# A change to a kernel

A Trainium2 kernel in raw Bass. Each change is traced through the code before it is run; then its result is given, and at the end why.

## The inputs

From the reference program:

~~~python
kernel_name = 'mk_seq_preln_d4_jaxref_r8_87b3b8'
~~~

The reference program's inputs, by name, type and shape:

~~~text
L0_attn_x: float32 [1, 2048, 128]
L0_attn_Wq: float32 [128, 128]
L0_attn_bq: float32 [128]
L0_attn_Wk: float32 [128, 128]
L0_attn_bk: float32 [128]
L0_attn_Wv: float32 [128, 128]
L0_attn_bv: float32 [128]
L0_attn_Wo: float32 [128, 128]
L0_attn_bo: float32 [128]
L0_ffn_W1: float32 [512, 128]
L0_ffn_W2: float32 [128, 512]
L0_ffn_ln_g: float32 [128]
L0_ffn_ln_b: float32 [128]
L0_ffn_router_W: float32 [64, 128]
L0_ffn_router_b: float32 [64]
L0_ffn_raw_U: float32 [64, 128]
L0_ffn_raw_V: float32 [64, 128]
L0_ffn_gamma: float32 [1, 1, 128]
L1_attn_Wq: float32 [128, 128]
L1_attn_bq: float32 [128]
L1_attn_Wk: float32 [128, 128]
L1_attn_bk: float32 [128]
L1_attn_Wv: float32 [128, 128]
L1_attn_bv: float32 [128]
L1_attn_Wo: float32 [128, 128]
L1_attn_bo: float32 [128]
L1_ffn_w1: float32 [128, 512]
L1_ffn_b1: float32 [512]
L1_ffn_w2: float32 [512, 128]
L1_ffn_b2: float32 [128]
L2_attn_Wq: float32 [128, 1024]
L2_attn_Wk: float32 [128, 256]
L2_attn_Wv: float32 [128, 256]
L2_attn_Wo: float32 [1024, 128]
L2_ffn_gate_w: float32 [128, 8]
L2_ffn_w1: float32 [8, 128, 512]
L2_ffn_b1: float32 [8, 512]
L2_ffn_w2: float32 [8, 512, 128]
L2_ffn_b2: float32 [8, 128]
L2_ffn_gamma: float32 [128]
L2_ffn_beta: float32 [128]
L3_attn_w_att_val: float32 [16, 8, 8]
L3_attn_wv_w: float32 [128, 128]
L3_attn_wv_b: float32 [128]
L3_attn_out_w: float32 [128, 128]
L3_attn_out_b: float32 [128]
L3_ffn_norm_scale: float32 [128]
L3_ffn_gate_w: float32 [128, 8]
L3_ffn_gate_b: float32 [8]
L3_ffn_mlp1_w: float32 [8, 128, 512]
L3_ffn_mlp1_b: float32 [8, 512]
L3_ffn_mlp2_w: float32 [8, 256, 128]
L3_ffn_mlp2_b: float32 [8, 128]
~~~

## The kernel

This version passes the check below. Parts that the changes do not touch are left out, as marked.

~~~python
from contextlib import ExitStack
import numpy as np
import concourse.bass as bass
from concourse import mybir
ALU = mybir.AluOpType
ACT = mybir.ActivationFunctionType
AX = mybir.AxisListType
F32 = mybir.dt.float32
F16 = mybir.dt.float16
P = 128
S = 2048
H = 16
CW = 512
CH = S // CW
TT = S // P
QK_BOUND = 2.0 ** 10
# ... lines 17 to 22 stand in the diff
    def clear():
        nc.clear_and_free_semaphores(taken)
        nc.all_engine_barrier()
    def sem(n):
        taken.append(nc.alloc_semaphore(f"{name}_{n}"))
        return taken[-1]
    ctx.callback(clear)
    return sem
def after(eng, sem, value):
    if not (isinstance(value, int) and value <= 0):
        eng.wait_ge(sem, value)
def normalise(nc, psum, name, src, dst, mean_w, pick, eps, centre=True, gain=None, shift=None):
    with ExitStack() as ctx:
        def sb(n, shape, dt=F32):
            return ctx.enter_context(nc.sbuf_tensor(f"{name}_{n}", shape, dt))
        sem = stage_semaphores(nc, ctx, name)
        centred = sb("centred", [P, S]) if centre else src
        squares = sb("squares", [P, S])
        spread = sb("spread", [P, CW])
        scale = sb("scale", [P, CW])
        eps_col = sb("eps_col", [P, 1])
        affine = sb("affine", [P, 2])
        affine_in = sem("affine_in")
        eps_set = sem("eps_set")
        mean_ready = sem("mean_ready")
        centred_ready = sem("centred_ready")
        squares_ready = sem("squares_ready")
        var_ready = sem("var_ready")
        spread_ready = sem("spread_ready")
        scale_ready = sem("scale_ready")
        picked = sem("picked")
        unit_ready = sem("unit_ready")
        VAR_BANK = CH
        def half(k):
            return slice(k * CW // 2, (k + 1) * CW // 2)
        block = ctx.enter_context(nc.Block())
        def part(t, c):
            return t[:, c * CW:(c + 1) * CW]
        @block.sync
        def _(sp):
            if gain is not None:
                sp.dma_start(affine[:, 0:1], gain).then_inc(affine_in, 16)
                if shift is not None:
                    sp.dma_start(affine[:, 1:2], shift).then_inc(affine_in, 16)
        @block.tensor
        def _(pe):
# ... lines 69 to 78 left out
            for k in range(2):
                pe.wait_ge(scale_ready, k + 1)
                for c in range(CH):
                    nc.tensor.matmul(psum[:, k * CH + c, 0:CW // 2], pick[:, c * P:(c + 1) * P],
                                     scale[:, half(k)], start=True, stop=True).then_inc(picked, 1)
        @block.scalar
        def _(act):
# ... lines 86 to 91 left out
            nc.scalar.activation(spread[:, :], psum[:, VAR_BANK, :], ACT.Sqrt,
                                 bias=eps_col[:, :]).then_inc(spread_ready, 1)
        @block.vector
        def _(dve):
# ... lines 96 to 102 left out
            for k in range(2):
                nc.vector.reciprocal(scale[:, half(k)], spread[:, half(k)]).then_inc(scale_ready, 1)
# ... lines 105 to 108 left out
            for k in range(2):
                for c in range(CH):
                    at = slice(c * CW + half(k).start, c * CW + half(k).stop)
                    dve.wait_ge(picked, k * CH + (c + 1))
                    if gain is None:
                        nc.vector.tensor_tensor(dst[:, at], centred[:, at], psum[:, k * CH + c, 0:CW // 2],
                                                ALU.mult).then_inc(unit_ready, 1)
                    else:
                        nc.vector.scalar_tensor_tensor(dst[:, at], centred[:, at], affine[:, 0:1],
                                                       psum[:, k * CH + c, 0:CW // 2], ALU.mult, ALU.mult
                                                       ).then_inc(unit_ready, 1)
            if shift is not None:
                for c in range(CH):
                    dve.wait_ge(unit_ready, CH + c + 1)
                    nc.vector.tensor_scalar(part(dst, c), part(dst, c), affine[:, 1:2], None, ALU.add)
def project_narrow(nc, psum, name, xn, mean_w, wq, wk, bq, bk, turned, rope, q_dram, k_dram,
                   preset=None):
    with ExitStack() as ctx:
        def sb(n, shape, dt=F32):
            return ctx.enter_context(nc.sbuf_tensor(f"{name}_{n}", shape, dt))
        sem = stage_semaphores(nc, ctx, name)
# ... lines 130 to 172 left out
        def _(sp):
            for dst, src in loads:
                sp.dma_start(dst, src).then_inc(w_in, 16)
# ... lines 176 to 180 left out
            for n, (i, c) in enumerate(tiles):
                sp.wait_ge(low_ready, n + 1)
                dst = (q_dram, k_dram)[i][:, :, c * CW:(c + 1) * CW]
                sp.dma_start(dst.rearrange("n p w -> p n w"), parts[:, n, :, :]).then_inc(stored, 16)
# ... lines 185 to 200 left out
        def _(act):
# ... lines 202 to 207 left out
            def biased(n):
                act.wait_ge(proj_ready, n + 1)
                nc.scalar.activation(value[:, n, :], psum[:, n % 2, :], ACT.Identity,
                                     bias=b[:, tiles[n][0]:tiles[n][0] + 1]).then_inc(value_ready, 1)
            def high(n):
                act.wait_ge(value_ready, n + 1)
                act.wait_ge(factor_ready, 2)
                nc.scalar.activation(parts[:, n, 0, :], value[:, n, :], ACT.Identity,
                                     scale=factor[:, tiles[n][0]:tiles[n][0] + 1]).then_inc(high_ready, 1)
# ... lines 217 to 221 left out
        def _(dve):
            done = [0]
            def link(ins):
                done[0] += 1
                ins.then_inc(step, 1)
                dve.wait_ge(step, done[0])
            def turn(n):
# ... lines 229 to 232 left out
                nc.vector.scalar_tensor_tensor(by_cos[:, n % 4, :], psum[:, n % 2, :], b[:, i:i + 1], cos[:, at],
                                               ALU.add, ALU.mult)
                nc.vector.scalar_tensor_tensor(by_sin[:, n % 4, :], psum[:, 2 + n % 2, :], b_turned[:, i:i + 1],
                                               sin[:, at], ALU.add, ALU.mult).then_inc(turned_done, 1)
            def low(n):
                i = tiles[n][0]
                dve.wait_ge(high_ready, n + 1)
                nc.vector.scalar_tensor_tensor(parts[:, n, 1, :], value[:, n, :], factor[:, i:i + 1],
                                               parts[:, n, 0, :], ALU.mult, ALU.subtract).then_inc(low_ready, 1)
            dve.wait_ge(rows_in, 32)
            link(nc.vector.tensor_tensor(b_squares[:, :, :], b_row[:, :, :], b_row[:, :, :], ALU.mult))
            dve.wait_ge(norms_ready, 1)
            link(nc.vector.scalar_tensor_tensor(bounds[:, :, :],
                                                psum[:, NORM_BANK, 0:2 * P].rearrange("p (i n) -> p i n", i=2),
                                                float(P * P), b_squares[:, :, :], ALU.mult, ALU.add))
# ... lines 248 to 250 left out
            nc.vector.tensor_tensor(ratio[:, :], unit[:, 0:1], bound[:, 1:2], ALU.mult).then_inc(ratio_ready, 1)
# ... lines 252 to 255 left out
            nc.vector.tensor_scalar(factor[:, :], unit[:, :], HALF_SCALE, None, ALU.mult).then_inc(factor_ready, 2)
# ... lines 257 to 271 left out
        def _(pool):
# ... lines 273 to 278 left out
            if rope is not None:
                for n in range(len(tiles)):
                    pool.wait_ge(turned_done, n + 1)
                    nc.gpsimd.tensor_tensor(value[:, n, :], by_cos[:, n % 4, :], by_sin[:, n % 4, :],
                                            ALU.add).then_inc(value_ready, 1)
def narrow_attention(nc, psum, name, xn, x, ident16, q_all, k_all, v_ext, q_dram, k_dram, wv, wo, bo, bv,
                     inv_dram):
    G = H // 4
# ... lines 287 to 297 left out
    with ExitStack() as ctx:
        def sb(n, shape, dt=F32):
            return ctx.enter_context(nc.sbuf_tensor(f"{name}_{n}", shape, dt))
        sem = stage_semaphores(nc, ctx, name)
# ... lines 302 to 337 left out
        order = [("bias", 0, 0)]
# ... lines 339 to 357 left out
        def _(sp):
            def load(dst_all, src, rows, groups, at, loaded):
                for j in range(4):
                    for r, part in enumerate(rows):
                        n = len(groups)
                        dst = dst_all[32 * j + 8 * r:32 * j + 8 * r + 8, :].rearrange("d (g t) -> d g t", g=G)
                        heads = src[part, :, at].rearrange("(g j d) t -> j d g t", g=G, j=4)[j]
                        sp.dma_start(dst[:, groups[0]:groups[0] + n, at],
# ... lines 366 to 410 left out
        def _(pe):
# ... lines 412 to 460 left out
            nc.tensor.matmul(psum[:, bank(("bias", 0, 0)), 0:1], w_dense[:, :], b_v[:, :],
# ... lines 462 to 497 left out
        def _(act):
            act.wait_ge(w_in, 64)
            act.wait_ge(ring_ready, 1)
            nc.scalar.activation(b_all[:, :], psum[:, bank(("bias", 0, 0)), 0:1], ACT.Identity,
                                 bias=b_o[:, :]).then_inc(ring_taken, 1)
# ... lines 503 to 515 left out
            def add_bias(c, part):
                act.wait_ge(ring_ready, entry["y", c, part] + 1)
                after(act, x_ready, c)
                nc.scalar.activation(y_sb[:, part * YW:(part + 1) * YW], psum[:, bank(("y", c, part)), 0:YW],
                                     ACT.Identity, bias=b_all[:, :]).then_inc(ring_taken, 1)
            copy_rows(0)
            for s in range(STEPS + PV_LAG):
                if s < STEPS:
                    for j in J_ORDER:
# ... lines 525 to 527 left out
                        nc.scalar.activation(probs[:, 4 * (s % SLOTS) + j, :], psum[:, bank(("score", s, j)), :],
                                             ACT.Exp, scale=float(8 ** -0.5) / HALF_SCALE ** 2).then_inc(ring_taken, 1)
# ... lines 530 to 539 left out
        def _(dve):
# ... lines 541 to 546 left out
            def split_max(u):
# ... lines 548 to 553 left out
                nc.vector.tensor_scalar(max_parts[:, 0:16], neg_max[:, :], 1.0 / ROW_UNIT, None,
                                        ALU.mult).then_inc(neg_step, 1)
                dve.wait_ge(neg_step, 2 * u + 2)
                nc.vector.scalar_tensor_tensor(max_parts[:, 16:32], neg_max[:, :], 1.0 / ROW_UNIT,
                                               max_parts[:, 0:16], ALU.mult, ALU.subtract).then_inc(parts_ready, 1)
# ... lines 559 to 572 left out
        def _(pool):
            nc.gpsimd.memset(w_o[:, :, :], 0.0).then_inc(inverse_clear, 1)
            nc.gpsimd.memset(inverse_all[:, :, :], 0.0).then_inc(inverse_clear, 1)
            for c in range(CH):
                pool.wait_ge(inverse_in, 64 * (c + 1))
                for g in range(G):
                    nc.gpsimd.tensor_tensor(o_sb[:, c % 2, g, :], o_sb[:, c % 2, g, :], inverse_all[:, g, :],
                                            ALU.mult).then_inc(scaled, 1)
                pool.wait_ge(ring_taken, entry["y", c, len(Y_STEPS) - 1] + 1)
                at = slice(c * CW, (c + 1) * CW)
                nc.gpsimd.tensor_tensor(x[:, at], x[:, at], y_sb[:, :], ALU.add).then_inc(x_ready, 1)
def project_wide(nc, psum, name, xn, mean_w, wq, wk, rope, q_hi, q_lo, k_hi, k_lo, exp_scale):
# ... lines 585 to 588 left out
    with ExitStack() as ctx:
        def sb(n, shape, dt=F32):
            return ctx.enter_context(nc.sbuf_tensor(f"{name}_{n}", shape, dt))
        sem = stage_semaphores(nc, ctx, name)
# ... lines 593 to 634 left out
        def _(sp):
            for dst, src in loads:
                sp.dma_start(dst, src).then_inc(w_in, 16)
# ... lines 638 to 663 left out
        def _(act):
# ... lines 665 to 667 left out
            nc.scalar.activation(bound[:, :], bound[:, :], ACT.Sqrt, scale=2.0 * P * P).then_inc(root_ready, 1)
# ... lines 669 to 672 left out
        def _(dve):
            done = [0]
            def link(ins):
                done[0] += 1
                ins.then_inc(step, 1)
                dve.wait_ge(step, done[0])
# ... lines 679 to 681 left out
            done[0] = 2
# ... lines 683 to 687 left out
            link(nc.vector.tensor_scalar(factor[:, :], unit[:, :], QK_BOUND, None, ALU.mult))
            link(nc.vector.tensor_tensor(both[:, :], factor[:, 0:1], factor[:, 1:2], ALU.mult))
            link(nc.vector.reciprocal(exp_scale[:, :], both[:, :]))
            link(nc.vector.tensor_scalar(exp_scale[:, :], exp_scale[:, :], 0.125, None, ALU.mult))
            for t in (w, w_turned):
                for k, at in ((0, slice(0, QJ)), (1, slice(QJ, J))):
                    nc.vector.tensor_scalar(t[:, at, :], t[:, at, :], factor[:, k:k + 1], None,
                                            ALU.mult).then_inc(weights_ready, 1)
            dve.wait_ge(tables_in, 32)
            def turn(t):
# ... lines 698 to 700 left out
                nc.vector.tensor_tensor(by_cos[:, t % R, :], psum[:, t % 2, :], cos[:, at], ALU.mult)
                nc.vector.tensor_tensor(by_sin[:, t % R, :], psum[:, 2 + t % 2, :], sin[:, at],
                                        ALU.mult).then_inc(turned_done, 1)
# ... lines 704 to 715 left out
        def _(pool):
# ... lines 717 to 720 left out
            for t in range(len(tiles)):
# ... lines 722 to 724 left out
                nc.gpsimd.tensor_tensor(value[:, t % R, :], by_cos[:, t % R, :], by_sin[:, t % R, :],
                                        ALU.add).then_inc(value_ready, 1)
# ... lines 727 to 730 left out
def wide_attention(nc, psum, name, xn, x, ident16, q_hi, q_lo, k_hi, k_lo, exp_scale, wv, wo, inv_dram):
    G = H // 4
# ... lines 733 to 741 left out
    with ExitStack() as ctx:
        def sb(n, shape, dt=F32):
            return ctx.enter_context(nc.sbuf_tensor(f"{name}_{n}", shape, dt))
        sem = stage_semaphores(nc, ctx, name)
# ... lines 746 to 922 left out
        def _(act):
# ... lines 924 to 944 left out
            for s in range(STEPS + PV_LAG):
                if s < STEPS:
                    for j in range(4):
# ... lines 948 to 953 left out
                        nc.scalar.activation(probs[:, 4 * (s % SLOTS) + j, :], psum[:, bank(("score", s, j)), :],
                                             ACT.Exp, scale=exp_scale).then_inc(ring_taken, 1)
# ... lines 956 to 967 left out
        def _(dve):
# ... lines 969 to 973 left out
            def split_max(u):
# ... lines 975 to 980 left out
                nc.vector.tensor_scalar(max_parts[:, 0:16], neg_max[:, :], 1.0 / MAX_UNIT, None,
                                        ALU.mult).then_inc(neg_step, 1)
                dve.wait_ge(neg_step, 2 * u + 2)
                nc.vector.scalar_tensor_tensor(max_parts[:, 16:32], neg_max[:, :], 1.0 / MAX_UNIT,
                                               max_parts[:, 0:16], ALU.mult, ALU.subtract).then_inc(parts_ready, 1)
            def add_up(s, j):
                u, kt = s // TT, s % TT
                if kt == 0:
                    return
                if kt == 1 and u > 1:
                    dve.wait_ge(ring_ready, entry["sum", u - 2, 0] + 1)
                dve.wait_ge(ring_taken, entry["score", s, j + 1] + 1)
                if kt > 1:
                    dve.wait_ge(dve_added, adds_through(s - 1) - 1 + j // 2)
                at = 4 * ((s - 1) % SLOTS) + j
                before = probs[:, at:at + 2, :] if kt == 1 else sums[:, u % 2, j:j + 2, :]
                at = 4 * (s % SLOTS) + j
                nc.vector.tensor_tensor(sums[:, u % 2, j:j + 2, :], before, probs[:, at:at + 2, :],
                                        ALU.add).then_inc(dve_added, 1)
# ... lines 1000 to 1003 left out
            for p in range(STEPS + OFF + 1):
# ... lines 1005 to 1007 left out
                if 1 <= s <= STEPS:
                    add_up(s - 1, 0)
# ... lines 1010 to 1013 left out
                if 1 <= s <= STEPS:
                    add_up(s - 1, 2)
# ... lines 1016 to 1019 left out
        def _(pool):
            def scale_out(u):
                pool.wait_ge(inverse_in, 64 * (u + 1))
                pool.wait_ge(o_copied, 2 * (u + 1))
                for b in range(2):
                    nc.gpsimd.tensor_tensor(o_sb[:, b, :], o_sb[:, b, :], inverse_all[:, b, :],
                                            ALU.mult).then_inc(scaled, 1)
            def add_y(u):
# ... lines 1028 to 1030 left out
                nc.gpsimd.tensor_tensor(x[:, at], x[:, at], y_sb[:, :], ALU.add).then_inc(x_ready, 1)
# ... lines 1032 to 1041 left out
def mlp(nc, psum, name, xn, w1_dram, b1_dram, w2_dram, b2_dram, x):
    HB = 4
    with ExitStack() as ctx:
        def sb(n, shape, dt=F32):
            return ctx.enter_context(nc.sbuf_tensor(f"{name}_{n}", shape, dt))
        sem = stage_semaphores(nc, ctx, name)
        w1 = sb("w1", [P, HB * P])
        w2 = sb("w2", [P, HB, P])
        b1 = sb("b1", [P, HB])
        b2 = sb("b2", [P, 1])
        hidden = sb("hidden", [P, HB, CW])
        w_in = sem("w_in")
        b_clear = sem("b_clear")
        h_ready = sem("h_ready")
        h_done = sem("h_done")
        y_ready = sem("y_ready")
        y_part = sem("y_part")
        x_ready = sem("x_ready")
        loads = [(w1[:, :], w1_dram), (w2[:, :, :], w2_dram)]
        if b1_dram is not None:
            loads += [(b1[:, :], b1_dram), (b2[:, :], b2_dram)]
        block = ctx.enter_context(nc.Block())
        @block.sync
        def _(sp):
            for dst, src in loads:
                sp.dma_start(dst, src).then_inc(w_in, 16)
        @block.tensor
        def _(pe):
            pe.wait_ge(w_in, 16 * len(loads))
            units = [(c, j) for c in range(CH) for j in range(HB)]
            def out(n):
                c, j = units[n]
                pe.wait_ge(h_done, n + 1)
                nc.tensor.matmul(psum[:, CH + c, :], w2[:, j, :], hidden[:, j, :], start=j == 0,
                                 stop=j == HB - 1).then_inc(y_part, 1)
            for n, (c, j) in enumerate(units):
                after(pe, h_done, n - 1)
                nc.tensor.matmul(psum[:, n % 2, :], w1[:, j * P:(j + 1) * P], xn[:, c * CW:(c + 1) * CW],
                                 start=True, stop=True).then_inc(h_ready, 1)
# ... lines 1081 to 1084 left out
        def _(act):
# ... lines 1086 to 1089 left out
            for c in range(CH):
                for j in range(HB):
                    act.wait_ge(h_ready, n + 1)
                    after(act, y_part, n - HB + 1)
                    nc.scalar.activation(hidden[:, j, :], psum[:, n % 2, :], ACT.Gelu,
                                         bias=b1[:, j:j + 1]).then_inc(h_done, 1)
                    n += 1
        @block.vector
        def _(dve):
            dve.wait_ge(w_in, 16 * len(loads))
            if b1_dram is None:
                nc.vector.memset(b2[:, :], 0.0).then_inc(y_ready, 1)
                nc.vector.memset(b1[:, :], 0.0).then_inc(b_clear, 1)
                dve.wait_ge(y_ready, 1)
            for c in range(CH):
                dve.wait_ge(y_part, HB * (c + 1))
                at = slice(c * CW, (c + 1) * CW)
                nc.vector.scalar_tensor_tensor(x[:, at], psum[:, CH + c, :], b2[:, 0:1], x[:, at],
                                               ALU.add, ALU.add).then_inc(x_ready, 1)
def route(nc, psum, name, t, w_dram, b_dram, E, gates_t, ident, kind):
    with ExitStack() as ctx:
        def sb(n, shape, dt=F32):
            return ctx.enter_context(nc.sbuf_tensor(f"{name}_{n}", shape, dt))
        sem = stage_semaphores(nc, ctx, name)
# ... lines 1114 to 1160 left out
        def _(dve):
# ... lines 1162 to 1167 left out
            for i in range(TT):
# ... lines 1169 to 1171 left out
                else:
                    ins = nc.vector.tensor_tensor(logits[:, i, :], psum[:, i % 4, 0:E], b[:, :], ALU.add)
# ... lines 1174 to 1176 left out
            if kind == "latent":
                link(nc.vector.tensor_scalar(t1[:, :, :], logits[:, :, :], 10.0, -10.0, ALU.min, ALU.max))
                link(nc.vector.tensor_scalar(t2[:, :, :], t1[:, :, :], -1.0, None, ALU.mult))
                nc.vector.tensor_tensor(t3[:, :, :], t1[:, :, :], t2[:, :, :], ALU.min).then_inc(act_in, 1)
                dve.wait_ge(act_out, 1)
                link(nc.vector.tensor_scalar(t3[:, :, :], t2[:, :, :], 1.0, None, ALU.add))
                nc.vector.tensor_scalar(logits[:, :, :], t3[:, :, :], -1.0, None, ALU.add).then_inc(act_in, 1)
                dve.wait_ge(act_in, 2)
                link(nc.vector.reciprocal(gates[:, :, :], logits[:, :, :]))
                link(nc.vector.tensor_tensor(logits[:, :, :], t2[:, :, :], gates[:, :, :], ALU.mult))
                dve.wait_ge(act_out, 2)
                link(nc.vector.tensor_tensor(t2[:, :, :], logits[:, :, :], t3[:, :, :], ALU.mult))
                link(nc.vector.tensor_scalar(t3[:, :, :], t1[:, :, :], 0.0, None, ALU.max))
                link(nc.vector.tensor_tensor(t1[:, :, :], t3[:, :, :], t2[:, :, :], ALU.add))
# ... lines 1191 to 1197 left out
                link(nc.vector.tensor_tensor(t2[:, :, :], t1[:, :, :], t3[:, :, :], ALU.mult))
                nc.vector.tensor_reduce(col[:, :], top[:, :, :], AX.X, ALU.add).then_inc(act_in, 1)
                dve.wait_ge(act_in, 3)
                link(nc.vector.tensor_scalar(col2[:, :], col[:, :], 1e-6, None, ALU.add))
                link(nc.vector.reciprocal(col3[:, :], col2[:, :]))
                dve.wait_ge(act_out, 3)
                link(nc.vector.tensor_tensor(col2[:, :], col3[:, :], index_f[:, :, 0], ALU.mult))
                nc.vector.tensor_tensor(gates[:, :, :], t2[:, :, :],
                                        col2[:, :].unsqueeze(2).broadcast_to(full), ALU.mult).then_inc(gates_ready, 1)
            else:
# ... lines 1208 to 1212 left out
                if kind == "probs":
                    link(nc.vector.tensor_reduce(col2[:, :], t2[:, :, :], AX.X, ALU.add))
                    link(nc.vector.reciprocal(col3[:, :], col2[:, :]))
                    link(nc.vector.tensor_tensor(t3[:, :, :], t2[:, :, :],
                                                 col3[:, :].unsqueeze(2).broadcast_to(full), ALU.mult))
# ... lines 1218 to 1231 left out
                link(nc.vector.tensor_tensor(logits[:, :, :], t1[:, :, :], t3[:, :, :], ALU.add))
                link(nc.vector.tensor_tensor(t1[:, :, :], logits[:, :, :], t2[:, :, :], ALU.mult))
                link(nc.vector.tensor_reduce(col2[:, :], t1[:, :, :], AX.X, ALU.add))
                link(nc.vector.reciprocal(col3[:, :], col2[:, :]))
                nc.vector.tensor_tensor(gates[:, :, :], t1[:, :, :],
                                        col3[:, :].unsqueeze(2).broadcast_to(full), ALU.mult).then_inc(gates_ready, 1)
# ... lines 1238 to 1242 left out
        def _(act):
            act.wait_ge(act_in, 1)
            if kind == "latent":
# ... lines 1246 to 1252 left out
def latent(nc, psum, name, xn, u_t_dram, u_dram, v_dram, gamma_dram, gates_t, x):
    E = 64
    with ExitStack() as ctx:
        def sb(n, shape, dt=F32):
            return ctx.enter_context(nc.sbuf_tensor(f"{name}_{n}", shape, dt))
        sem = stage_semaphores(nc, ctx, name)
# ... lines 1259 to 1271 left out
        h_ready = sem("h_ready")
# ... lines 1273 to 1277 left out
        def _(sp):
            for dst, src in ((u_t[:, :], u_t_dram), (uv[:, 0, :], u_dram), (uv[:, 1, :], v_dram),
                             (gamma[:, :], gamma_dram)):
                sp.dma_start(dst, src).then_inc(w_in, 16)
        @block.tensor
        def _(pe):
            pe.wait_ge(w_in, 64)
            for c in range(CH):
                nc.tensor.matmul(psum[0:E, c, :], u_t[:, :], xn[:, c * CW:(c + 1) * CW], start=True,
                                 stop=True).then_inc(h_ready, 1)
            for c in range(CH):
                pe.wait_ge(mixed_ready, c + 1)
                nc.tensor.matmul(psum[:, CH + c, :], uv[:, 1, :], mixed[:, c, :], start=True,
                                 stop=True).then_inc(y_ready, 1)
        @block.scalar
        def _(act):
            act.wait_ge(length_ready, 1)
            nc.scalar.activation(root[:, :], length[:, :], ACT.Sqrt).then_inc(root_ready, 1)
        @block.vector
        def _(dve):
            count = [0]
            def link(ins):
                count[0] += 1
                ins.then_inc(step, 1)
                dve.wait_ge(step, count[0])
            dve.wait_ge(w_in, 64)
            link(nc.vector.tensor_tensor(squares[:, :, :], uv[:, :, :], uv[:, :, :], ALU.mult))
            nc.vector.tensor_reduce(length[:, :], squares[:, :, :], AX.X, ALU.add).then_inc(length_ready, 1)
            dve.wait_ge(root_ready, 1)
            link(nc.vector.tensor_scalar(length[:, :], root[:, :], 1e-6, None, ALU.max))
            link(nc.vector.reciprocal(inverse[:, :], length[:, :]))
            link(nc.vector.tensor_tensor(both[:, :], inverse[:, 0:1], inverse[:, 1:2], ALU.mult))
            for c in range(CH):
                dve.wait_ge(h_ready, c + 1)
                nc.vector.scalar_tensor_tensor(mixed[:, c, :], psum[0:E, c, :], both[:, 0:1],
                                               gates_t[0:E, c * CW:(c + 1) * CW], ALU.mult,
                                               ALU.mult).then_inc(mixed_ready, 1)
            for c in range(CH):
                dve.wait_ge(y_ready, c + 1)
                at = slice(c * CW, (c + 1) * CW)
                nc.vector.scalar_tensor_tensor(x[:, at], psum[:, CH + c, :], gamma[:, 0:1], x[:, at],
                                               ALU.mult, ALU.add).then_inc(x_ready, 1)
def experts(nc, psum, name, t, residual, gates_t, gates_dram, w1_dram, b1_dram, w2_dram, b2_dram, x, kind):
    E, HB = 8, 4
    OB = 4 if kind == "gelu" else 2
    with ExitStack() as ctx:
        def sb(n, shape, dt=F32):
            return ctx.enter_context(nc.sbuf_tensor(f"{name}_{n}", shape, dt))
        sem = stage_semaphores(nc, ctx, name)
        w1 = sb("w1", [P, E, HB * P])
        w2 = sb("w2", [P, E, OB, P])
        b1 = sb("b1", [P, E * HB])
        b2 = sb("b2", [E, P])
        gate = sb("gate", [P, E, CW])
        hidden = sb("hidden", [P, 4, CW])
# ... lines 1333 to 1348 stand in the diff
        bias_ready = sem("bias_ready")
# ... lines 1350 to 1359 stand in the diff
        NH = E * HB
# ... lines 1361 to 1368 stand in the diff
            sp.dma_start(b1[:, :], b1_dram).then_inc(b_in, 16)
            sp.dma_start(b2[:, :], b2_dram).then_inc(b_in, 16)
            for e in range(E):
                sp.dma_start(w1[:, e, :], w1_dram[:, e, :]).then_inc(w_in[e], 16)
                sp.dma_start(w2[:, e, :, :], w2_dram[:, e, :, :]).then_inc(w_in[e], 16)
            sp.wait_ge(gates_out, 16)
            def chunk(c):
                for e in range(E):
                    after(sp, y_taken, c * E + (e + 1 - E))
                    sp.dma_start(gate[:, e, :], gates_dram[e, bass.ds(c * CW, CW)].partition_broadcast(P)
                                 ).then_inc(gate_in[e], 16)
            over_chunks(sp, chunk)
        @block.tensor
        def _(pe):
            def out(c, k):
                e, j = k // OB, k % OB
                pe.wait_ge(h_done, c * NY + (k + 1))
                if j == 0:
                    after(pe, y_taken, c * E + (e - 1))
                nc.tensor.matmul(psum[:, 4 + e % 2, :], w2[:, e % E, j, :], hidden[:, k % 4, :],
                                 start=j == 0, stop=j == OB - 1).then_inc(y_part, 1)
            def chunk(c):
                pe.wait_ge(b_in, 32)
                after(pe, extra_ready, c)
                nc.tensor.matmul(psum[:, 6, :], b2[:, :], gates_t[0:E, bass.ds(c * CW, CW)], start=True,
                                 stop=True).then_inc(bias_ready, 1)
                for e in range(E):
                    pe.wait_ge(w_in[e], 32)
                    for i, j in enumerate(order):
                        k = e * HB + i
# ... lines 1399 to 1409 stand in the diff
                out(CH, k)
# ... lines 1411 to 1421 stand in the diff
                        for j in range(HB):
                            n = c * NH + (e * HB + j)
                            act.wait_ge(h_ready, n + 1)
                            after(act, y_part, n - HB + 1)
                            nc.scalar.activation(hidden[:, j, :], psum[:, j, :], ACT.Gelu,
                                                 bias=b1[:, e * HB + j:e * HB + j + 1]).then_inc(h_done, 1)
                    else:
# ... lines 1429 to 1481 stand in the diff
                pool.wait_ge(y_taken, c * E + (e + 1))
                if e == 0:
                    pool.wait_ge(extra_ready, c + 1)
                    after(pool, x_ready, c)
                    nc.gpsimd.tensor_tensor(total[:, :], extra[:, :], gated[:, 0, :],
                                            ALU.add).then_inc(total_step, 1)
                else:
# ... lines 1489 to 1512 stand in the diff
        x = ctx.enter_context(nc.sbuf_tensor("x", [P, S], F32))
        xn = ctx.enter_context(nc.sbuf_tensor("xn", [P, S], F32))
        ident = ctx.enter_context(nc.sbuf_tensor("ident", [P, P], F32))
        mean_w = ctx.enter_context(nc.sbuf_tensor("mean_w", [P, P], F32))
        pick = ctx.enter_context(nc.sbuf_tensor("pick", [P, CH * P], F32))
        loaded = ctx.enter_context(nc.semaphore("loaded"))
        def dram(name, shape, dt=F32):
            return nc.dram_tensor(name, shape, dt).ap()
        ident16 = ctx.enter_context(nc.sbuf_tensor("ident16", [P, P], F16))
        ident_set = ctx.enter_context(nc.semaphore("ident_set"))
        def narrow_layer(n, wq, wk, bq, bk, turned, rope, heads, fresh):
            q_all, k_all, v_ext = heads
            q, k = dram(f"q{n}", (2, P, S), F16), dram(f"k{n}", (2, P, S), F16)
            project_narrow(nc, psum, f"proj{n}", xn, mean_w, wq, wk, bq, bk, turned, rope, q, k,
                           (k_all, v_ext) if fresh else None)
            narrow_attention(nc, psum, f"att{n}", xn, x, ident16, q_all, k_all, v_ext, q, k, a[f"l{n}_wv"],
                             a[f"l{n}_wo"], a[f"l{n}_bo"], a[f"l{n}_bv"],
                             dram(f"inv{n}", (CH, 4, 4, CW)))
        with nc.sbuf_tensor("q_all", [P, 4 * S], F16) as q_all, nc.sbuf_tensor("k_all", [P, 4 * S], F16) as k_all, \
                nc.sbuf_tensor("v_ext", [P, TT, H, 32], F32) as v_ext:
            heads = (q_all, k_all, v_ext)
            with nc.Block() as block:
                @block.sync
                def _(sp):
                    for c in range(CH):
                        at = slice(c * CW, (c + 1) * CW)
                        sp.dma_start(x[:, at], a["x_t"][:, at]).then_inc(loaded, 16)
                    sp.dma_start(ident[:, :], a["identity"]).then_inc(loaded, 16)
                    sp.dma_start(pick[:, :], a["pick"]).then_inc(loaded, 16)
                    sp.wait_ge(loaded, 16 * (CH + 2))
                @block.vector
                def _(dve):
                    nc.vector.memset(mean_w[:, :], 1.0 / P)
                @block.scalar
                def _(act):
                    act.wait_ge(loaded, 16 * (CH + 2))
                    nc.scalar.copy(ident16[:, :], ident[:, :]).then_inc(ident_set, 1)
                    act.wait_ge(ident_set, 1)
            normalise(nc, psum, "norm0a", x, xn, mean_w, pick, 1e-5)
            narrow_layer(0, a["l0_wq"], a["l0_wk"], a["l0_bq"], a["l0_bk"], None, None, heads, True)
            normalise(nc, psum, "norm0f", x, xn, mean_w, pick, 1e-5)
            with nc.sbuf_tensor("gates0", [64, S], F32) as gates_t:
                with nc.sbuf_tensor("router_in0", [P, S], F32) as router_in:
# ... lines 1556 to 1576 left out
        with nc.sbuf_tensor("gates2", [8, S], F32) as gates_t, nc.sbuf_tensor("expert_in2", [P, S], F32) as t:
            normalise(nc, psum, "norm2e", xn, t, mean_w, pick, 1e-5, gain=a["l2_gamma"], shift=a["l2_beta"])
            route(nc, psum, "route2", t, a["l2_gate"], None, 8, gates_t, ident, "probs")
            experts(nc, psum, "moe2", t, xn, gates_t, dram("gates2_dram", (8, S)), a["l2_w1"], a["l2_b1"], a["l2_w2"],
                    a["l2_b2"], x, "gelu")
# ... lines 1582 to 1587 left out
        with nc.sbuf_tensor("gates3", [8, S], F32) as gates_t, nc.sbuf_tensor("expert_in3", [P, S], F32) as t:
            normalise(nc, psum, "norm3e", xn, t, mean_w, pick, 1e-5, centre=False, gain=a["l3_norm"])
            route(nc, psum, "route3", t, a["l3_gate"], a["l3_gate_b"], 8, gates_t, ident, "logits")
            experts(nc, psum, "moe3", t, xn, gates_t, dram("gates3_dram", (8, S)), a["l3_w1"], a["l3_b1"], a["l3_w2"],
                    a["l3_b2"], x, "swiglu")
# ... lines 1593 to 1598 left out
def rope_tables(dim, rows, turn):
    inv = (1.0 / 10000.0 ** (np.arange(0, dim, 2, dtype=np.float32) / np.float32(dim))).astype(np.float32)
    angle = np.outer(inv, np.arange(S, dtype=np.float32)).astype(np.float32)
    d = np.arange(rows) % dim
    sign = np.where(turn(d), np.float32(-1), np.float32(1))[:, None]
    angle = angle[d % (dim // 2)]
    return np.cos(angle).astype(np.float32), (np.sin(angle) * sign).astype(np.float32)
def layout(i):
    def rows(w):
        return np.ascontiguousarray(w)
    def col(b):
        return rows(np.reshape(b, (P, 1)))
    a = {"x_t": rows(i["L0_attn_x"][0].T), "identity": np.eye(P, dtype=np.float32),
         "zero_col": np.zeros((P, 1), np.float32)}
    h = np.arange(P)[:, None]
    a["pick"] = np.repeat(h == 32 * np.arange(CH)[None, :], P, axis=1).astype(np.float32)
    head = np.where(h < 3 * H, h % H, -1)
    a["spread_narrow"] = (np.arange(P)[None, :] // 8 == head).astype(np.float32)
    a["spread_wide"] = (np.arange(8 * P)[None, :] // 64 == head).astype(np.float32)
# ... lines 1618 to 1627 left out
    pair = np.arange(P) ^ 1
# ... lines 1629 to 1638 left out
    for s, n in (("q", 1024), ("k", 256)):
        a[f"l2_w{s}_turned"] = rows(i[f"L2_attn_W{s}"][:, np.arange(n) ^ 32])
# ... lines 1641 to 1647 left out
    wq = np.zeros((P, P), np.float32)
# ... lines 1649 to 1654 left out
    halves = np.concatenate([np.arange(0, 512, 2), np.arange(1, 512, 2)])
# ... lines 1656 to 1660 left out
def kernel(**inputs):
# ... lines 1662 to 1665 left out
    for name, value in layout({k: np.asarray(v) for k, v in inputs.items()}).items():
        value = np.ascontiguousarray(value)
        arrays[f"in_{name}"] = value
        args[name] = nc.dram_tensor(f"in_{name}", value.shape, mybir.dt.from_np(value.dtype),
                                    kind="ExternalInput").ap()
    out = nc.dram_tensor("out_y_t", (P, S), F32, kind="ExternalOutput").ap()
    block_stack(nc, args, out)
    r = _run(nc, [arrays], core_ids=[0])
    return np.ascontiguousarray(r.results[0]["out_y_t"].T)[None]
~~~

## The check

Each version is built for the chip and then run in the instruction-level simulator with its race detector on. The run must end, and the outputs must be finite and agree with the reference within bounds. A version can fail by a data race, a semaphore race, a deadlock, NaN or inf, wrong values, a read of memory that it has not written, or a refusal by the build. The simulator fills memory that was never written with NaN and refuses most reads of bytes that still belong to an earlier tile.

## Change 1, to the kernel above

~~~diff
--- before.py
+++ after.py
@@ -17,6 +17,9 @@
 MAX_UNIT = 2.0 ** 12
 HALF_SCALE = 2.0 ** 4
 ROW_UNIT = 2.0 ** 15
+GLU_LIMIT = 7.0
+GLU_ALPHA = 1.702
+GLU_TOP = GLU_LIMIT / (1.0 + float(np.exp(-GLU_ALPHA * GLU_LIMIT)))
 ROW_UNIT_PAIR = float(np.array([0x78007800], np.uint32).view(np.float32)[0])
 def stage_semaphores(nc, ctx, name):
     taken = []
@@ -1333,16 +1336,17 @@
         gated = sb("gated", [P, 2, CW])
         total = sb("total", [P, CW])
         extra = sb("extra", [P, CW])
+        b_sig = sb("b_sig", [P, E * HB])
+        b_lin = sb("b_lin", [P, E * HB])
+        sig = sb("sig", [P, 4, CW])
         glu = sb("glu", [P, 4, CW])
-        sig = sb("sig", [P, 4, CW])
         lin = sb("lin", [P, 4, CW])
-        prod = sb("prod", [P, 4, CW])
+        clipped = sb("clipped", [P, 4, CW])
         w_in = [sem(f"w_in{e}") for e in range(E)]
         b_in = sem("b_in")
         gates_out = sem("gates_out")
         gate_in = [sem(f"gate_in{e}") for e in range(E)]
         h_ready = sem("h_ready")
-        raw_ready = sem("raw_ready")
         h_done = sem("h_done")
         y_part = sem("y_part")
         y_taken = sem("y_taken")
@@ -1350,10 +1354,11 @@
         total_step = sem("total_step")
         extra_ready = sem("extra_ready")
         x_ready = sem("x_ready")
+        b_ready = sem("b_ready")
+        sig_ready = sem("sig_ready")
         glu_ready = sem("glu_ready")
-        sig_ready = sem("sig_ready")
         lin_ready = sem("lin_ready")
-        prod_ready = sem("prod_ready")
+        clipped_ready = sem("clipped_ready")
         block = ctx.enter_context(nc.Block())
         order = [0, 1, 2, 3] if kind == "gelu" else [0, 2, 1, 3]
         NY = E * OB
@@ -1361,8 +1366,12 @@
         OUT_LAG = 2 if kind == "gelu" else 3
         def over_chunks(eng, body):
             body(0)
-            with eng.Fori(1, CH) as c:
-                body(c)
+            if kind == "swiglu":
+                for c in range(1, CH):
+                    body(c)
+            else:
+                with eng.Fori(1, CH) as c:
+                    body(c)
         @block.sync
         def _(sp):
             sp.dma_start(gates_dram[:, :], gates_t[0:E, :]).then_inc(gates_out, 16)
@@ -1399,11 +1408,11 @@
                         if kind == "gelu":
                             after(pe, h_done, c * NH + (k - 3))
                         else:
-                            after(pe, raw_ready, c * NH + 2 * (k // 2 - 1))
+                            after(pe, lin_ready if i % 2 else glu_ready, c * NY + (k // 2 - 1))
                         nc.tensor.matmul(psum[:, k % 4, :], w1[:, e, j * P:(j + 1) * P],
                                          t[:, bass.ds(c * CW, CW)], start=True, stop=True).then_inc(h_ready, 1)
                         done = k + 1 if kind == "gelu" else k // 2 + 1
-                        if (kind == "gelu" or j >= 2) and (not isinstance(c, int) or done > OUT_LAG):
+                        if (kind == "gelu" or j >= 2) and (not isinstance(c, int) or c or done > OUT_LAG):
                             out(c, done - 1 - OUT_LAG)
             over_chunks(pe, chunk)
             for k in range(-OUT_LAG, 0):
@@ -1411,11 +1420,8 @@
         @block.scalar
         def _(act):
             act.wait_ge(b_in, 32)
-            def gate_half(c, k):
-                act.wait_ge(glu_ready, c * NY + (k + 1))
-                after(act, h_done, c * NY + (k - 3))
-                nc.scalar.activation(sig[:, k % 4, :], glu[:, k % 4, :], ACT.Sigmoid,
-                                     scale=1.702).then_inc(sig_ready, 1)
+            if kind == "swiglu":
+                act.wait_ge(b_ready, 2)
             def chunk(c):
                 for e in range(E):
                     if kind == "gelu":
@@ -1429,53 +1435,67 @@
                         for j in range(2):
                             k = e * 2 + j
                             n = c * NY + k
-                            after(act, prod_ready, c * NY + (k - 3))
-                            for i, dst in ((0, glu), (1, lin)):
-                                b = e * HB + 2 * i + j
-                                act.wait_ge(h_ready, c * NH + (2 * k + i + 1))
-                                nc.scalar.activation(dst[:, k % 4, :], psum[:, (2 * k + i) % 4, :], ACT.Identity,
-                                                     bias=b1[:, b:b + 1]).then_inc(raw_ready, 1)
-                            if k:
-                                gate_half(c, k - 1)
-                if kind == "swiglu":
-                    gate_half(c, NY - 1)
+                            b = e * HB + j
+                            act.wait_ge(h_ready, c * NH + (2 * k + 1))
+                            after(act, glu_ready, c * NY + (k - 3))
+                            nc.scalar.activation(sig[:, k % 4, :], psum[:, 2 * k % 4, :], ACT.Sigmoid,
+                                                 bias=b_sig[:, b:b + 1], scale=GLU_ALPHA).then_inc(sig_ready, 1)
+                            act.wait_ge(h_ready, c * NH + (2 * k + 2))
+                            after(act, clipped_ready, c * NY + (k - 3))
+                            nc.scalar.activation(lin[:, k % 4, :], psum[:, (2 * k + 1) % 4, :], ACT.Identity,
+                                                 bias=b_lin[:, b + 2:b + 3]).then_inc(lin_ready, 1)
             over_chunks(act, chunk)
         @block.vector
         def _(dve):
             dve.wait_ge(b_in, 32)
+            if kind == "swiglu":
+                nc.vector.tensor_scalar(b_sig[:, :], b1[:, :], GLU_ALPHA, None, ALU.mult).then_inc(b_ready, 1)
+                nc.vector.tensor_scalar(b_lin[:, :], b1[:, :], 1.0, None, ALU.add).then_inc(b_ready, 1)
+            def glu_half(k):
+                b = k // 2 % E * HB + k % 2
+                dve.wait_ge(sig_ready, k + 1)
+                after(dve, h_done, k - 3)
+                nc.vector.scalar_tensor_tensor(glu[:, k % 4, :], psum[:, 2 * k % 4, :], b1[:, b:b + 1],
+                                               sig[:, k % 4, :], ALU.add, ALU.mult).then_inc(glu_ready, 1)
+            def product(k):
+                dve.wait_ge(clipped_ready, k + 1)
+                dve.wait_ge(glu_ready, k + 1)
+                after(dve, y_part, k - 3)
+                nc.vector.scalar_tensor_tensor(hidden[:, k % 4, :], glu[:, k % 4, :], GLU_TOP, clipped[:, k % 4, :],
+                                               ALU.min, ALU.mult).then_inc(h_done, 1)
             def take(c, e):
                 dve.wait_ge(gate_in[e], c * 16 + 16)
                 dve.wait_ge(y_part, c * NY + (e * OB + OB))
                 after(dve, total_step, c * E + (e - 1))
                 nc.vector.tensor_tensor(gated[:, e % 2, :], psum[:, 4 + e % 2, :], gate[:, e, :],
                                         ALU.mult).then_inc(y_taken, 1)
-            def chunk(c):
-                at = bass.ds(c * CW, CW)
+            def start_total(c):
                 dve.wait_ge(bias_ready, c + 1)
                 after(dve, total_step, c * E)
-                nc.vector.tensor_tensor(extra[:, :], psum[:, 6, :], residual[:, at],
+                nc.vector.tensor_tensor(extra[:, :], psum[:, 6, :], residual[:, bass.ds(c * CW, CW)],
                                         ALU.add).then_inc(extra_ready, 1)
+            def chunk(c):
+                start_total(c)
                 for e in range(E):
-                    if kind == "swiglu":
-                        for j in range(2):
-                            k = e * 2 + j
-                            dve.wait_ge(raw_ready, c * NH + (2 * k + 1))
-                            nc.vector.tensor_scalar(glu[:, k % 4, :], glu[:, k % 4, :], 7.0, None,
-                                                    ALU.min).then_inc(glu_ready, 1)
-                            dve.wait_ge(raw_ready, c * NH + (2 * k + 2))
-                            nc.vector.tensor_scalar(lin[:, k % 4, :], lin[:, k % 4, :], 7.0, -7.0, ALU.min,
-                                                    ALU.max).then_inc(lin_ready, 1)
-                            dve.wait_ge(glu_ready, c * NY + (k + 1))
-                            dve.wait_ge(lin_ready, c * NY + (k + 1))
-                            after(dve, h_done, c * NY + (k - 3))
-                            nc.vector.scalar_tensor_tensor(prod[:, k % 4, :], lin[:, k % 4, :], 1.0,
-                                                           glu[:, k % 4, :], ALU.add, ALU.mult
-                                                           ).then_inc(prod_ready, 1)
                     if e >= 2:
                         take(c, e - 2)
                 take(c, E - 2)
                 take(c, E - 1)
-            over_chunks(dve, chunk)
+            if kind == "swiglu":
+                for n in range(CH * E + 2):
+                    if n < CH * E:
+                        for k in (2 * n, 2 * n + 1):
+                            glu_half(k)
+                            if k:
+                                product(k - 1)
+                    elif n == CH * E:
+                        product(CH * NY - 1)
+                    if n >= 2:
+                        take((n - 2) // E, (n - 2) % E)
+                    if n < CH * E and n % E == 1:
+                        start_total(n // E)
+            else:
+                over_chunks(dve, chunk)
         @block.gpsimd
         def _(pool):
             def add_up(c, e):
@@ -1489,24 +1509,30 @@
                     pool.wait_ge(total_step, c * E + e)
                     nc.gpsimd.tensor_tensor(total[:, :], total[:, :], gated[:, e % 2, :],
                                             ALU.add).then_inc(total_step, 1)
-            def chunk(c):
-                for e in range(E):
-                    if kind == "swiglu":
-                        for j in range(2):
-                            k = e * 2 + j
-                            pool.wait_ge(prod_ready, c * NY + (k + 1))
-                            pool.wait_ge(sig_ready, c * NY + (k + 1))
-                            after(pool, y_part, c * NY + (k - 3))
-                            nc.gpsimd.tensor_tensor(hidden[:, k % 4, :], prod[:, k % 4, :], sig[:, k % 4, :],
-                                                    ALU.mult).then_inc(h_done, 1)
-                    if e >= 2:
-                        add_up(c, e - 2)
-                add_up(c, E - 2)
-                add_up(c, E - 1)
+            def finish(c):
                 at = bass.ds(c * CW, CW)
                 pool.wait_ge(total_step, (c + 1) * E)
                 nc.gpsimd.tensor_tensor(x[:, at], x[:, at], total[:, :], ALU.add).then_inc(x_ready, 1)
-            over_chunks(pool, chunk)
+            def chunk(c):
+                for e in range(E):
+                    add_up(c, e)
+                finish(c)
+            def clip(k):
+                pool.wait_ge(lin_ready, k + 1)
+                after(pool, h_done, k - 3)
+                nc.gpsimd.tensor_scalar(clipped[:, k % 4, :], lin[:, k % 4, :], GLU_LIMIT + 1.0, 1.0 - GLU_LIMIT,
+                                        ALU.min, ALU.max).then_inc(clipped_ready, 1)
+            if kind == "swiglu":
+                for n in range(CH * E + 2):
+                    if n < CH * E:
+                        clip(2 * n)
+                        clip(2 * n + 1)
+                    if n >= 2:
+                        add_up((n - 2) // E, (n - 2) % E)
+                        if (n - 2) % E == E - 1:
+                            finish((n - 2) // E)
+            else:
+                over_chunks(pool, chunk)
 def block_stack(nc, a, out):
     with ExitStack() as ctx:
         psum = ctx.enter_context(nc.psum_tensor("psum", [P, 8, CW], F32))
~~~

### Trace

1. Hunks in order. (a) Constants `GLU_LIMIT`, `GLU_ALPHA`, `GLU_TOP`. (b) Buffers: `b_sig`, `b_lin` [P,32] added, `prod` replaced by `clipped`. (c) Semaphores: `raw_ready`, `prod_ready` go, `b_ready`, `clipped_ready` come. (d) `over_chunks` unrolls for swiglu. (e) The PE wait for banks 0-3 changes, and the `out` guard gains `or c`. (f) ACT writes `sig` and `lin` straight from PSUM. (g) DVE gains `glu_half`, `product`, `start_total` and one loop over 32 experts. (h) Pool gains `clip` and a matching loop; the gelu `chunk` is simplified.

2. Space. The four [P,4,CW] buffers cost 8 KiB each before and after; growth is 256 B per partition. Experts hold about 97 KiB, with roughly 40 KiB of outer tensors. Semaphore count: five dropped or kept against five now, so equal.

3. Is the arithmetic the same? The old code computed g = min(raw,7), sig(1.702g), clamp(lin,±7)+1. The new `sig` is Sigmoid(1.702·psum + 1.702·b), with `b_sig` = 1.702·b1. Then `glu` = (psum+b)·sig, and `min` with `GLU_TOP` = 7·sigmoid(11.914). For g between 0 and 7, g·sigmoid(1.702g) rises and stays under the top; for g>7 it exceeds the top and is cut; for negative g it is negative and untouched. Equal. `lin` = psum+b+1, clipped to [-6, 8], equals clamp+1. The product matches.

4. Indices. `order` is [0,2,1,3], so unit u puts its gate half in bank 2u%4 and its linear half in (2u+1)%4. ACT uses column `e * HB + j` and `b + 2`; the removed code used `2 * i + j`, the same. `k // 2 % E * HB + k % 2` parses as ((k//2)%8)*4 + k%2: k=0 gives 0, k=17 gives 1, k=63 gives 29. Correct. `2 * k % 4` is (2k)%4.

5. PE reuse of banks 0-3. Local k=4 (unit 2) waits `glu_ready` ≥ 1, so unit 0's DVE read is complete; that read waited `sig_ready` ≥ 1, so ACT's read of the same bank is over too. k=5 waits `lin_ready` ≥ 1. At c=1, k=0: `glu_ready` ≥ 15, unit 14 done, which used bank 0. At c=3, k=31: `lin_ready` ≥ 62, unit 61 read bank 3. No bank is rewritten early. ACT and DVE reads of one gate bank are serialised by `dve.wait_ge(sig_ready, k + 1)`; the linear bank has only ACT as reader.

6. Slot reuse, depth four. `sig` slot: ACT waits `glu_ready` ≥ n-3, reader of n-4 finished. `lin`: `clipped_ready` ≥ n-3. `glu`: `after(dve, h_done, k - 3)`, product k-4 finished. `clipped`: Pool waits `h_done` ≥ k-3. `hidden`: `after(dve, y_part, k - 3)`, with `y_part` rising once per `out` in unit order. For k=16 this needs 13, i.e. `out` of unit 12. All covered.

7. Read-after-write. `product` waits both `clipped_ready` and `glu_ready`; the latter matters because the Trainium skill's VectorE page says queue order does not make a same-engine read-after-write safe. ACT's `act.wait_ge(b_ready, 2)` orders `b_sig` and `b_lin`, whose writers follow DVE's `b_in` ≥ 32. `b1` itself is read by DVE after that same wait. In gelu neither bias buffer is written or read.

8. The `out` guard. At c=0, units 0-2 skip. At c=1, done=1 gives k=-3: e=-2, j=1, slot 1, wait `h_done` ≥ 14; global unit 13, slot 1. k=-2: e=-1, j=0, bank 5, wait `y_taken` ≥ 6, expert 5 taken from bank 5. Tail `out(4,-1)` waits `h_done` ≥ 64. Each unit is output once, 64 in total.

9. Deadlock: DVE trip n=0: glu_half(0), glu_half(1), product(0). Product 0 needs clip(0), which needs only `lin_ready` 1. n=1: halves 2, 3, products 1, 2, then `start_total(0)` on `bias_ready` 1, issued first by PE. PE needs `extra_ready` ≥ 1 only at chunk 1, after units 0-15; DVE has passed n=1 by then.
 Trip n=2: product(4) is not yet due; product(3) and product(4) follow halves 4 and 5; product(4) needs `y_part` ≥ 1, `out(0)`, issued after unit 3. `take(0)` needs `y_part` ≥ 2, `out(1)`, issued after unit 4 on `h_done` ≥ 2. Both available.

10. Correction to step 9: at n=2, product(4) is indeed due, following glu_half(5); its wait is satisfied as shown.

11. Chunk boundary, n=9. Halves 18, 19 and products 17, 18; `take(7)` needs `y_part` ≥ 16, `out(15)`, issued after unit 18 with `h_done` ≥ 16. Then `start_total(1)` needs `total_step` ≥ 8, Pool's add_up of expert 7, in Pool trip 9 after clip(18), clip(19). Clip(19) needs `h_done` ≥ 16 and `lin_ready` 20; ACT's lin(19) needs unit 19, whose PE predecessor is `out(15)`. None of those depends on `start_total(1)`. Pool's expert 8 add needs `extra_ready` 2 in trip 10, after. `take(10)` needs `total_step` ≥ 9 at n=12. No cycle. Can Pool block clips behind add_up(n-2)? That needs take(n-2), which follows product(2n), needing only clip(2n), already issued in that trip.

12. End. n=32: product(63), `take(30)` needs `y_part` 62, tail `out(4,-3)`. Tail `out(4,-2)` waits `y_taken` ≥ 30, met by n=31. n=33: take(31) needs 64. Pool's trip 33 runs `finish(3)` on `total_step` 32. SP's gate loads at chunk c wait the previous take of that expert, so `gate_in[e]` never has two loads in flight.

13. `extra`, `total`, `gated`: `start_total(c)` waits the whole previous total; add_up(c,0) waits `x_ready` c, hence after `finish(c-1)`; take m waits add m-2. The simplified gelu Pool chunk keeps add order and `finish`; the DVE gelu chunk is the old one.

14. Operand legality. `glu_half` has one PSUM tensor and one SBUF tensor. `product` takes two SBUF tensors both from partition 0. `clip` runs on Pool with SBUF only, two immediates; Pool never touches PSUM. The Trainium skill does not say outright that Pool takes a `tensor_scalar` with min and max, so a small doubt stays there. Each semaphore rises from one engine, in order, so no count can be met by another increment.

15. Weighing. No failing trace was found. The riskiest access is PE's overwrite of a gate bank that now has two readers, ACT and DVE; `after(pe, lin_ready if i % 2 else glu_ready, ...)` with DVE's `sig_ready` wait closes it. The remaining doubt is the Pool instruction. The forecast is a pass.

Verdict before the run: it passes the check (chance of passing: 89 in 100).

### Result

The version passed the check. It also gave the right result on a Trainium2 chip.

## Why change 1 passed

A near version deadlocked:

~~~text
DeadlockException: Deadlock detected!
simulate(): machine quiescent with 17 timeline(s) still parked — deadlock:
  Core 0: DVE waits for PE, PE waits for DVE.
  The program has branches, so an instruction said to be still to come may never run.
  Core 0: DVE is stuck at I-51160 (EventSemaphore, just before kernel.py:1466): moe3_y_part (Sem122) is 15 and must be >= 16. PE I-50569 (Matmult, kernel.py:1393) adds 1 on each pass of its loop, and PE is stuck in that loop at I-50585; 18 more instructions would add to it.
[cut]
~~~

From that version to this one (the hunks that bear on the fault; 3 others are left out):

~~~diff
--- before.py
+++ after.py
@@ -1466,23 +1470,31 @@
                 nc.vector.tensor_tensor(gated[:, e % 2, :], psum[:, 4 + e % 2, :], gate[:, e, :],
                                         ALU.mult).then_inc(y_taken, 1)
-            def chunk(c):
-                at = bass.ds(c * CW, CW)
+            def start_total(c):
                 dve.wait_ge(bias_ready, c + 1)
                 after(dve, total_step, c * E)
-                nc.vector.tensor_tensor(extra[:, :], psum[:, 6, :], residual[:, at],
+                nc.vector.tensor_tensor(extra[:, :], psum[:, 6, :], residual[:, bass.ds(c * CW, CW)],
                                         ALU.add).then_inc(extra_ready, 1)
+            def chunk(c):
+                start_total(c)
                 for e in range(E):
-                    if kind == "swiglu":
-                        for k in (2 * e, 2 * e + 1):
-                            glu_half(c, k)
-                            if k:
-                                product(c, k - 1)
                     if e >= 2:
                         take(c, e - 2)
-                if kind == "swiglu":
-                    product(c, NY - 1)
                 take(c, E - 2)
                 take(c, E - 1)
-            over_chunks(dve, chunk)
+            if kind == "swiglu":
+                for n in range(CH * E + 2):
+                    if n < CH * E:
+                        for k in (2 * n, 2 * n + 1):
+                            glu_half(k)
+                            if k:
+                                product(k - 1)
+                    elif n == CH * E:
+                        product(CH * NY - 1)
+                    if n >= 2:
+                        take((n - 2) // E, (n - 2) % E)
+                    if n < CH * E and n % E == 1:
+                        start_total(n // E)
+            else:
+                over_chunks(dve, chunk)
         @block.gpsimd
         def _(pool):
@@ -1498,21 +1510,28 @@
                     nc.gpsimd.tensor_tensor(total[:, :], total[:, :], gated[:, e % 2, :],
                                             ALU.add).then_inc(total_step, 1)
-            def chunk(c):
-                for e in range(E):
-                    if kind == "swiglu":
-                        for j in range(2):
-                            k = e * 2 + j
-                            pool.wait_ge(lin_ready, c * NY + (k + 1))
-                            after(pool, h_done, c * NY + (k - 3))
-                            nc.gpsimd.tensor_scalar(clipped[:, k % 4, :], lin[:, k % 4, :], GLU_LIMIT + 1.0,
-                                                    1.0 - GLU_LIMIT, ALU.min, ALU.max).then_inc(clipped_ready, 1)
-                    if e >= 2:
-                        add_up(c, e - 2)
-                add_up(c, E - 2)
-                add_up(c, E - 1)
+            def finish(c):
                 at = bass.ds(c * CW, CW)
                 pool.wait_ge(total_step, (c + 1) * E)
                 nc.gpsimd.tensor_tensor(x[:, at], x[:, at], total[:, :], ALU.add).then_inc(x_ready, 1)
-            over_chunks(pool, chunk)
+            def chunk(c):
+                for e in range(E):
+                    add_up(c, e)
+                finish(c)
+            def clip(k):
+                pool.wait_ge(lin_ready, k + 1)
+                after(pool, h_done, k - 3)
+                nc.gpsimd.tensor_scalar(clipped[:, k % 4, :], lin[:, k % 4, :], GLU_LIMIT + 1.0, 1.0 - GLU_LIMIT,
+                                        ALU.min, ALU.max).then_inc(clipped_ready, 1)
+            if kind == "swiglu":
+                for n in range(CH * E + 2):
+                    if n < CH * E:
+                        clip(2 * n)
+                        clip(2 * n + 1)
+                    if n >= 2:
+                        add_up((n - 2) // E, (n - 2) % E)
+                        if (n - 2) % E == E - 1:
+                            finish((n - 2) // E)
+            else:
+                over_chunks(pool, chunk)
 def block_stack(nc, a, out):
     with ExitStack() as ctx:
~~~

The likeliest break was the hand-over between 512-column chunks, since PE runs each expert's second matmul late: `OUT_LAG` is 3, so unit 15's `out` is issued only after unit 18's first-layer matmuls.

In the near version DVE finished a chunk with `take(c, E - 1)` before any `glu_half` of the next chunk. The message has DVE stuck with `moe3_y_part` at 15, needing 16, which is `take(0, 7)`. PE had issued `out` through unit 14. Its next matmul, local k=4 of chunk 1, needs `glu_ready` ≥ 16 + 1 = 17, which `glu_half` of unit 16 would give, queued on DVE behind that take. The message names only DVE and PE; that I-50585 is this wait is likely.

Now `for n in range(CH * E + 2)` with `if n >= 2:` before `take((n - 2) // E, (n - 2) % E)` puts halves 16 to 19 and products through 18 ahead of that take. Pool needed the same move: product 16 needs clip 16, which stood behind `add_up(c, E - 1)`. Now clips 16 to 19 precede expert 7's add.

The deciding rule comes from code and message: an in-order queue must not hold a wait ahead of the work that satisfies it.

The trace in hindsight. The forecast was right. Step 11 decided it: at n=9 `take(7)` needs `y_part` 16, given by `out(15)` after unit 18, and halves 16 to 19 are already issued. It left unsaid the `glu_ready` ≥ 17 wait on which PE likely stuck in the near version.

False: step 9's "product(4) is not yet due"; trip n=2 issues product(3), then product(4), as step 10 corrects. False: step 14's "Each semaphore rises from one engine, in order"; `b_in` and each `w_in[e]` rise by two DMAs, whose completions the DMA page does not order. Their waits for the full 32 close it.

The pass, in simulator and on chip, settles the doubt about Pool's `tensor_scalar` with min and max. No step rested on left-out lines.

To carry over. When one engine's output runs several units late across a loop boundary, check every other in-order queue there: work of the next iteration that the late output needs must stand before the wait for that output.
